# A change to a kernel

A Trainium2 kernel in raw Bass. Each change is traced through the code before it is run; then its result is given, and at the end why.

## The inputs

From the reference program:

~~~python
kernel_name = 'mk_gps_d2_gnn_r16_9e2c30'
~~~

The reference program's inputs, by name, type and shape:

~~~text
x: float32 [3125, 256]
src: int32 [100000]
dst: int32 [100000]
L0_gnn_Wq: float32 [2, 256, 256]
L0_gnn_Wk: float32 [2, 256, 256]
L0_gnn_Wv: float32 [2, 256, 256]
L0_gnn_Wo: float32 [2, 256, 256]
L0_gnn_ln_g: float32 [2, 256]
L0_gnn_ln_b: float32 [2, 256]
L0_gnn_w1: float32 [256, 1024]
L0_gnn_b1: float32 [1024]
L0_gnn_w2: float32 [1024, 256]
L0_gnn_b2: float32 [256]
L0_mix_w_qkv: float32 [768, 256, 5]
L0_mix_bn_gamma: float32 [768]
L0_mix_bn_beta: float32 [768]
L0_mix_w_dw: float32 [768, 1, 5]
L0_mix_w_pw: float32 [768, 32, 1]
L0_mix_w_res: float32 [256, 512, 1]
L0_mix_b_res: float32 [256]
L0_ffn_attention_mask: float32 [8, 1, 1, 256]
L0_ffn_wr: float32 [256, 1]
L0_ffn_br: float32 [1]
L0_ffn_w1: float32 [256, 1024]
L0_ffn_b1: float32 [1024]
L0_ffn_w2: float32 [1024, 256]
L0_ffn_b2: float32 [256]
L1_gnn_W: float32 [256, 256]
L1_mix_Wq: float32 [4, 256, 256]
L1_mix_Wk: float32 [4, 256, 256]
L1_mix_Wv: float32 [4, 256, 256]
L1_mix_Wo: float32 [4, 256, 256]
L1_mix_bo: float32 [4, 256]
L1_mix_ln1_g: float32 [4, 256]
L1_mix_ln1_b: float32 [4, 256]
L1_mix_W1: float32 [4, 256, 1024]
L1_mix_b1: float32 [4, 1024]
L1_mix_W2: float32 [4, 1024, 256]
L1_mix_b2: float32 [4, 256]
L1_mix_ln2_g: float32 [4, 256]
L1_mix_ln2_b: float32 [4, 256]
L1_ffn_W_gat: float32 [256, 16]
L1_ffn_att_src: float32 [4, 4]
L1_ffn_att_dst: float32 [4, 4]
L1_ffn_b_gat: float32 [16]
L1_ffn_ln_gamma: float32 [16]
L1_ffn_ln_beta: float32 [16]
L1_ffn_W1: float32 [4, 256, 512]
L1_ffn_b1: float32 [4, 512]
L1_ffn_W2: float32 [4, 512, 256]
L1_ffn_b2: float32 [4, 256]
L1_ffn_edge_index: int32 [2, 65536]
~~~

## The kernel

This version passes the check below. Parts that the changes do not touch are left out, as marked.

~~~python
from contextlib import ExitStack, contextmanager
import math
import numpy as np
import concourse.bass as bass
from concourse import mybir
F32 = mybir.dt.float32
I32 = mybir.dt.int32
ALU = mybir.AluOpType
ACT = mybir.ActivationFunctionType
AX = mybir.AxisListType.X
N, D, E = 3125, 256, 100000
P = 125
NT = N // P
ET = E // P
NV = 832
CH, CS = 16, NV // 16
HEADS, DK = 8, 32
SEQ = CS * P
GG = 4
GROUPS = NV // GG
# ... lines 21 to 30 left out
def phase(nc, g, *names):
    COUNT[0] += 1
    sems = [nc.alloc_semaphore(f"{n}_{COUNT[0]}") for n in names]
    with nc.Block() as block:
        yield block, dict(zip(names, sems))
    nc.clear_and_free_semaphores(sems)
    nc.all_engine_barrier()
# ... lines 38 to 44 left out
def before(eng, sem, t, unit=1, more=0, light=False):
    (eng.wait_ge if light else hold_on(eng))(sem, (t + 1) * unit + more)
def this(eng, sem, t, unit=1, more=0, light=False):
    (eng.wait_ge if light else hold_on(eng))(sem, (t + 2) * unit + more)
def landed(eng, sem, t, unit, light=False):
    (eng.wait_ge if light else hold_on(eng))(sem, (t + 1) * unit)
# ... lines 51 to 59 left out
def col(ap, t, width=1):
    return ap[:, bass.ds(t * width, width)]
def setup(nc, ctx):
    g = Names()
    arena = ctx.enter_context(nc.sbuf_tensor("arena", [128, 39104], F32))
    def view(off, size, parts=128):
        return arena[0:parts, off:off + size]
    g.view = view
    g.x = view(0, NT * D, P)
    g.h = view(6400, NT * D, P)
    g.b2 = view(12800, NT * D, P)
    g.b3 = view(19200, NT * D, P)
    g.b4 = view(25600, NT * D, P)
    g.b5 = view(32000, NT * D, P)
    g.sums = view(12800, NT * (D + 9), P)
    g.score = view(19430, NV * HEADS, P)
# ... lines 76 to 81 stand in the diff
    visit_rel = sb("visit_rel", [128, NV])
    g.srcv, g.dstv, g.relv = visit_src[0:P, :], visit_dst[0:P, :], visit_rel[0:P, :]
    EC = E2 // 128
    g.srcv_e, g.dstv_e, g.dlo = visit_src[:, 0:EC], visit_dst[:, 0:EC], visit_rel[:, 0:EC].bitcast(I32)
    g.wrow = sb("wrow", [1, NV], I32)
# ... lines 87 to 96 left out
    g.places = view(38400, E2 // 128).bitcast(I32)
# ... lines 98 to 106 left out
    g.ps = ctx.enter_context(nc.psum_tensor("ps", [128, 8, 512], F32))
    g.psT = g.ps[:, 0, 0:500]
# ... lines 109 to 111 left out
def constants(nc, g):
    with phase(nc, g, "made", "filled") as (block, s):
        it = g.view(0, 128).bitcast(I32)
        @block.gpsimd
        def _(pool):
            nc.gpsimd.iota(it, [[1, 128]], base=0, channel_multiplier=0).then_inc(s["made"], 1)
            nc.gpsimd.memset(g.ident[:, :], 0.0).then_inc(s["made"], 1)
            nc.gpsimd.memset(g.ones[:, :], 1.0).then_inc(s["made"], 1)
            nc.gpsimd.memset(g.unit[:, :], 1.0).then_inc(s["made"], 1)
            nc.gpsimd.memset(g.eps[:, :], 1e-5).then_inc(s["made"], 1)
            pool.wait_ge(s["made"], 5)
            nc.gpsimd.affine_select(out=g.ident[:, :], in_=g.ident[:, :], compare_op=ALU.not_equal, fill=1.0,
                                    base=0, pattern=[[-1, 128]], channel_multiplier=1).then_inc(s["filled"], 1)
        @block.vector
        def _(dve):
            dve.wait_ge(s["made"], 5)
            nc.vector.tensor_copy(g.iota[:, :], it).then_inc(s["filled"], 1)
def plan_visits(nc, g, src, dst, d):
# ... lines 130 to 132 left out
    v = g.view
    d0 = v(0, 8 * P, 100).bitcast(I32)
    last = v(1000, 8, 100)
# ... lines 136 to 159 left out
    with phase(nc, g, "loaded", "iotas", "step", "key_ready", "key_stored", "key_back", "tau_ready", "gathered",
               "made", "turned", "kept", "keys_stored", "keys_back", "stored", "pad_ready") as (block, s):
        @block.gpsimd
        def _(pool):
            nc.gpsimd.iota(thr_i, [[P, 24]], base=P, channel_multiplier=0).then_inc(s["iotas"], 1)
            nc.gpsimd.iota(tau_i, [[100, 8]], base=0, channel_multiplier=1).then_inc(s["iotas"], 1)
            nc.gpsimd.iota(vi, [[VP, VC]], base=0, channel_multiplier=1).then_inc(s["iotas"], 1)
            pool.wait_ge(s["tau_ready"], 1)
            for c in range(VC):
                at = bass.IndirectOffsetOnAxis(taui[:, c:c + 1], 0)
                nc.gpsimd.indirect_dma_start(gs[:, c * P:(c + 1) * P], None, src_rows, at).then_inc(s["gathered"], 16)
                nc.gpsimd.indirect_dma_start(gd[:, c * P:(c + 1) * P], None, dst_rows, at).then_inc(s["gathered"], 16)
        @block.sync
        def _(sp):
# ... lines 174 to 187 left out
            sp.dma_start(d.keys[8 + NV * P:16 + NV * P].rearrange("(a v) -> a v", a=1), pad).then_inc(s["keys_stored"], 16)
            sp.wait_ge(s["made"], 1)
            sp.dma_start(d.keys[8:8 + NV * P].rearrange("(c p e) -> p c e", c=VC, p=VP),
# ... lines 191 to 197 left out
        def _(dve):
# ... lines 199 to 203 left out
            step(V.tensor_copy(last, d0[:, P - 1:8 * P:P]))
# ... lines 205 to 208 left out
            step(V.tensor_tensor(c3, last.unsqueeze(2).to_broadcast([100, 8, 24]),
# ... lines 210 to 229 left out
            V.scalar_tensor_tensor(inn, df, 1.0, inn, ALU.add, ALU.mult).then_inc(s["made"], 1)
            for c in range(VC):
                dve.wait_ge(s["turned"], c + 1)
# ... lines 233 to 239 left out
            step(V.tensor_tensor(g.link, keys[:, 1:SEQ + 2], keys[:, 0:SEQ + 1], ALU.not_equal))
            V.tensor_scalar(g.link, g.link, -BIG, None, ALU.mult)
        @block.tensor
        def _(pe):
            pe.wait_ge(s["made"], 1)
            for c in range(VC):
                if c >= 2:
                    pe.wait_ge(s["kept"], c - 1)
                a, b = c * P, (c + 1) * P
                bank = g.ps[0:P, 2 * (c % 2), 0:512]
# ... lines 250 to 260 stand in the diff
        @block.sync
        def _(sp):
            sp.dma_start(out.rearrange("(t p) n -> p t n", p=P),
                         ap.rearrange("p (t n) -> p t n", t=NT)).then_inc(s["written"], 16)
            sp.wait_ge(s["written"], 16)
def layernorm(nc, g, x, out, scratch, gamma=None, beta=None):
# ... lines 267 to 273 left out
    with phase(nc, g, "step", "counted", "var_ready", "std_ready", "ready", "scaled", "loaded") as (block, s):
        if gamma is not None:
            @block.sync
            def _(sp):
                sp.dma_start(g.w1[0:P, 0:D], gamma.partition_broadcast(P)).then_inc(s["loaded"], 16)
                sp.dma_start(g.w1[0:P, D:2 * D], beta.partition_broadcast(P)).then_inc(s["loaded"], 16)
# ... lines 280 to 308 left out
        def _(act):
            act.wait_ge(s["var_ready"], 1)
            nc.scalar.activation(std, var, ACT.Sqrt, bias=g.eps[0:P, :], scale=1.0 / D).then_inc(s["std_ready"], 1)
            act.wait_ge(s["ready"], 1)
            with act.Fori(0, (NT - half) // 5) as i:
                for n in range(5):
                    t = i * 5 + (half + n)
                    nc.scalar.activation(col(out, t, D), col(x, t, D), ACT.Identity, bias=col(shift, t),
                                         scale=col(rstd, t)).then_inc(s["scaled"], 1)
def tile_pass(nc, g, src, nk, outs, loads, finish, scale=None, affine=None, hidden=None, bias=False, tables=None, row=None, side=None):
# ... lines 319 to 327 left out
    with phase(nc, g, "loaded", "staged", "turned", "fetched", "up_a", "up_b", "act_a", "act_b", "down",
# ... lines 329 to 332 left out
        def _(sp):
            for dst, dram in loads:
                sp.dma_start(dst, dram, allow_slow_non_contiguous=True).then_inc(s["loaded"], 16)
            if tables:
                n = 16 * len(tables)
                sp.sem_inc(s["written"], n)
                with sp.Fori(0, NT) as t:
                    this(sp, s["stored"], t)
                    for dram, ap in tables:
                        sp.dma_start(dram[bass.ds(t * P, P), :], ap).then_inc(s["written"], 16)
                this(sp, s["written"], NT - 1, n)
        @block.scalar
        def _(act):
# ... lines 346 to 350 left out
            def stage(t, u):
                kw = {} if scale is None else {"scale": col(scale, t)}
                nc.scalar.activation(stage_[u], src[:, bass.ds(t * (row or C), C)], ACT.Copy, **kw).then_inc(s["staged"], 1)
            def round_(t, u, ahead):
                if ahead:
                    this(act, s["turned"], t)
# ... lines 357 to 375 left out
        def _(pe):
            pe.sem_inc(s["turned"], 1)
# ... lines 378 to 380 left out
            def turn(t, u):
# ... lines 382 to 384 left out
                ins.then_inc(s["turned"], 1)
            def round_(t, u, last):
# ... lines 387 to 395 left out
                if not last:
# ... lines 397 to 414 left out
        def _(dve):
# ... lines 416 to 418 left out
            def fetch(t, u):
                this(dve, s["turned"], t)
# ... lines 421 to 427 left out
            def round_(t, u, last):
                if not last:
# ... lines 430 to 439 left out
def penalty_indices(nc, g, a):
    EC = E2 // 128
    sI, dI = g.view(19200, EC).bitcast(I32), g.view(19800, EC).bitcast(I32)
    sF, dF = g.view(20400, EC), g.view(21000, EC)
    ei = a["L1_ffn_edge_index"]
    with phase(nc, g, "loaded", "step") as (block, s):
        @block.sync
        def _(sp):
            sp.dma_start(sI, ei[0].rearrange("(p c) -> p c", p=128)).then_inc(s["loaded"], 16)
            sp.dma_start(dI, ei[1].rearrange("(p c) -> p c", p=128)).then_inc(s["loaded"], 16)
# ... lines 450 to 460 left out
def fill_penalties(nc, g, d):
    def side(block, s):
        fill = g.view(19200, N, P)
        @block.gpsimd
        def _(pool):
            nc.gpsimd.memset(fill, -BIG).then_inc(s["side_a"], 1)
            pool.wait_ge(s["side_a"], 1)
            for t in range(NT):
                nc.gpsimd.dma_start(d.pen[t * P * N:(t + 1) * P * N].rearrange("(p n) -> p n", p=P),
                                    fill).then_inc(s["side_b"], 16)
            pool.wait_ge(s["side_b"], 16 * NT)
    return side
def lift_penalties(nc, g, d, start, count):
    GS = 8
    def side(block, s):
        @block.gpsimd
        def _(pool):
            pool.sem_inc(s["side_a"], 1)
            with pool.Fori(0, count // GS) as i:
                nc.gpsimd.tensor_copy(g.place_ix[:, :], g.places[:, bass.ds(i * GS + start, GS)]).then_inc(s["side_a"], 1)
                this(pool, s["side_a"], i)
                for j in range(GS):
                    nc.gpsimd.indirect_dma_start(d.pen.rearrange("(n o) -> n o", o=1),
                                                 bass.IndirectOffsetOnAxis(g.place_ix[:, j:j + 1], 0), g.zero[:, :], None,
# ... lines 485 to 487 left out
def add_into(ps, dst, coef, width=D):
# ... lines 489 to 497 left out
def mlp(nc, g, src, w1, b1, w2, b2, func, dst, coef, affine=None, scale=None, extra=(), side=None):
# ... lines 499 to 501 left out
    loads = [(w3(g.w1, 2, H), split_k(w1, 2)), (w3(g.w2, nj, D), split_k(w2, nj)),
             (g.vec[:, 0:nj], b1.rearrange("(j p) -> p j", p=128)),
             (g.brow[:, :], b2.rearrange("(a n) -> a n", a=1))] + list(extra)
    tile_pass(nc, g, src, 2, [(mm_weights(g.w2, D), down)], loads, add_into(down, dst, coef),
              scale=scale, hidden=(H, func), bias=True, affine=affine, side=side)
def groups(i, c):
    return i * RC + c, i * 2 + c // 2, c % 2
def one_hots(nc, g, oh, k):
# ... lines 510 to 525 stand in the diff
        def _(pool):
            with pool.Fori(0, GROUPS // RC) as i:
                for c in range(RC):
                    hold(pool, used[c % 2], i * 2 + c // 2 + 1)
                    nc.gpsimd.tensor_copy(ix[:, c * GG:(c + 1) * GG],
                                          g.srcv[:, bass.ds(i * (RC * GG) + c * GG, GG)]).then_inc(s["indexed"], 1)
                    hold(pool, s["indexed"], i * RC + c + 1)
# ... lines 533 to 538 stand in the diff
                act.sem_inc(q_, 1)
            with act.Fori(0, GROUPS // RC) as i:
                for c in range(RC):
                    k, r, u = groups(i, c)
                    this(act, turned[u], r, light=True)
                    nc.scalar.copy(ohT[u].rearrange("p (j n) -> p j n", j=GG), psT[u]).then_inc(kept[u], 1)
        @block.tensor
        def _(pe):
            for q_ in turned + picked:
                pe.sem_inc(q_, 1)
            def turn(r, u):
                this(pe, hot[u], r, light=True)
                for j in range(GG):
                    ins = nc.tensor.transpose(psT[u][:, j, :], oh[u][:, j * P:(j + 1) * P], g.ident[0:P, 0:P])
                ins.then_inc(turned[u], 1)
            def pick(k, r, u):
                this(pe, kept[u], r)
                before(pe, used[u], r, more=1)
                for j in range(GG):
                    tile = pe.value_load(g.wrow[0:1, bass.ds(k * GG + j, 1)], min_val=0, max_val=NT - 1)
                    ins = nc.tensor.matmul(psQ[u][:, j, :], ohT[u][:, j * P:(j + 1) * P], q[:, bass.ds(tile * D, D)],
                                           start=True, stop=True)
                ins.then_inc(picked[u], 1)
            def round_(i, c, last):
                k, r, u = groups(i, c)
                if not last:
# ... lines 565 to 571 left out
                round_(GROUPS // RC - 1, c, c == RC - 1)
        @block.vector
        def _(dve):
            for q_ in used + used + hot + [s["reduced"]]:
# ... lines 576 to 589 stand in the diff
            for k in range(2):
                one_hots(nc, g, oh[k], k).then_inc(hot[k], 1)
            with dve.Fori(0, GROUPS // RC - 1) as i:
                for c in range(RC):
# ... lines 594 to 596 left out
def segment_softmax(nc, g):
    sc4 = g.score.rearrange("p (c s h) -> p c s h", c=CH, s=CS)
    with ExitStack() as ctx:
# ... lines 600 to 608 left out
        with phase(nc, g, "staged", "turned", "kept") as (block, s):
            @block.vector
            def _(dve):
                dve.sem_inc(s["staged"], 1)
                with dve.Fori(0, CS) as i:
                    before(dve, s["turned"], i)
                    nc.vector.tensor_copy(st.rearrange("p (c h) -> p c h", c=CH),
                                          sc4[:, :, bass.ds(i, 1), :].rearrange("p c s h -> p c (s h)")).then_inc(s["staged"], 1)
            @block.tensor
            def _(pe):
                pe.sem_inc(s["turned"], 1)
                with pe.Fori(0, CS) as i:
                    this(pe, s["staged"], i)
                    before(pe, s["kept"], i)
                    nc.tensor.transpose(psA, st, g.ident[0:P, 0:P]).then_inc(s["turned"], 1)
            @block.scalar
            def _(act):
                act.sem_inc(s["kept"], 1)
                with act.Fori(0, CS) as i:
                    this(act, s["turned"], i)
                    nc.scalar.copy(col(g.scan, i, P), psA).then_inc(s["kept"], 1)
        with phase(nc, g, "step", "put", "rowed", "carried", "turned_back") as (block, s):
# ... lines 631 to 633 left out
            def _(dve):
                V = nc.vector
                step = Steps(dve, s["step"])
                for n in range(2):
                    if n == 0:
                        dst, data, link = fwd, g.scan, g.link[:, 0:SEQ]
                        end = SEQ - 1
                    else:
                        dst, data, link = g.scan[:, ::-1], fwd[:, ::-1], g.link[:, 1:SEQ + 1][:, ::-1]
                        end = 0
                    step(V.tensor_reduce(ends[:, 0:1], g.link[:, n:SEQ + n], AX, ALU.min))
                    step(V.tensor_tensor_scan(dst, link, data, -BIG, ALU.add, ALU.max))
# ... lines 646 to 663 left out
                    if n == 0:
                        step(V.tensor_tensor_scan(fwd, link, data, init[:, :], ALU.add, ALU.max))
                    else:
                        step(V.tensor_tensor_scan(dst, link, data, init[:, :], ALU.add, ALU.max))
            @block.tensor
            def _(pe):
                for n in range(2):
                    pe.wait_ge(s["put"], n + 1)
                    nc.tensor.transpose(psR[:, 0:128], ends[:, 0:1], g.ident[:, :])
                    nc.tensor.transpose(psR[:, 128:256], ends[:, 1:2], g.ident[:, :]).then_inc(s["rowed"], 1)
                    pe.wait_ge(s["carried"], n + 1)
                    nc.tensor.matmul(psC, rows[0:1, 384:512], g.ones[0:1, 0:1], start=True, stop=True).then_inc(s["turned_back"], 1)
        with phase(nc, g, "staged", "turned", "kept", "maxed") as (block, s):
# ... lines 677 to 679 left out
            def _(act):
                act.sem_inc(s["staged"], 1)
                with act.Fori(0, CS) as i:
                    before(act, s["turned"], i)
                    nc.scalar.copy(st2, col(g.scan, i, P)).then_inc(s["staged"], 1)
            @block.tensor
            def _(pe):
                pe.sem_inc(s["turned"], 1)
                with pe.Fori(0, CS) as i:
                    this(pe, s["staged"], i)
                    before(pe, s["kept"], i)
                    nc.tensor.transpose(psB, st2, g.ident[:, :]).then_inc(s["turned"], 1)
            @block.vector
            def _(dve):
                dve.sem_inc(s["kept"], 1)
                with dve.Fori(0, CS) as i:
                    this(dve, s["turned"], i)
                    sl = sc4[:, :, bass.ds(i, 1), :].rearrange("p c s h -> p c (s h)")
                    nc.vector.tensor_tensor(sl, sl, psB.rearrange("p (c h) -> p c h", c=CH), ALU.subtract).then_inc(s["kept"], 1)
        with phase(nc, g, "done") as (block, s):
            @block.scalar
            def _(act):
                nc.scalar.activation(g.score, g.score, ACT.Exp, scale=1.0 / math.sqrt(DK)).then_inc(s["done"], 1)
# ... lines 703 to 708 stand in the diff
    oh = [w[0:P, W:W + GG * P] for w in (g.w1, g.w2)]
    ix = g.ht[0:P, 0:RC * GG].bitcast(I32)
    names = [f"got{c}" for c in range(RC)] + [f"{n}{u}" for n in ("made", "summed") for u in range(2)]
    with phase(nc, g, "indexed", "zeroed", "side", "added", *names) as (block, s):
        got = [s[f"got{c}"] for c in range(RC)]
        made, summed = ([s[f"{n}{u}"] for u in range(2)] for n in ("made", "summed"))
        freed = made if weighted else summed
        m2, s2 = (1, 0) if weighted else (0, 1)
        @block.gpsimd
        def _(pool):
            with pool.Fori(0, GROUPS // RC) as i:
                for c in range(RC):
                    hold(pool, freed[c % 2], i * 2 + c // 2 + 1)
                    nc.gpsimd.tensor_copy(ix[:, c * GG:(c + 1) * GG],
                                          g.srcv[:, bass.ds(i * (RC * GG) + c * GG, GG)]).then_inc(s["indexed"], 1)
                    hold(pool, s["indexed"], i * RC + c + 1)
                    for j in range(c * GG, (c + 1) * GG):
                        nc.gpsimd.indirect_dma_start(ring[:, j * D:(j + 1) * D], None, table,
                                                     bass.IndirectOffsetOnAxis(ix[:, j:j + 1], 0)).then_inc(got[c], 16)
        @block.scalar
        def _(act):
            if weighted:
                act.wait_ge(s["zeroed"], 2)
                with act.Fori(0, GROUPS // RC) as i:
                    for c in range(RC):
                        k, r, u = groups(i, c)
                        before(act, summed[u], r, more=s2)
                        nc.scalar.copy(ms[u][:, :, D:D + HEADS],
                                       g.score[:, bass.ds(k * (GG * HEADS), GG * HEADS)]
                                       .rearrange("p (j h) -> p j h", j=GG)).then_inc(s["side"], 1)
# ... lines 739 to 751 stand in the diff
                ins = one_hots(nc, g, oh[u], k)
                if weighted:
                    landed(dve, got[c], i, 16 * GG, light=True)
                    wide = [P, GG, HEADS, DK]
                    ins = V.tensor_tensor(ms[u][:, :, 0:D].rearrange("p j (h d) -> p j h d", h=HEADS),
                                          ring[:, c * GG * D:(c + 1) * GG * D].rearrange("p (j h d) -> p j h d", j=GG, h=HEADS),
                                          g.score[:, bass.ds(k * (GG * HEADS), GG * HEADS)]
                                          .rearrange("p (j h) -> p j h", j=GG).unsqueeze(3).to_broadcast(wide), ALU.mult)
                ins.then_inc(made[u], 1)
            def add(k, r, u):
                tiles = [dve.value_load(g.wrow[0:1, bass.ds(k * GG + j, 1)], min_val=0, max_val=NT - 1) for j in range(GG)]
# ... lines 763 to 769 stand in the diff
                if not first:
                    k, r, u = groups(i, c)
                    add(k - 1, r - 1 + u, 1 - u)
            R = GROUPS // RC
            for c in range(RC):
                round_(0, c, c == 0)
            with dve.Fori(1, R) as i:
# ... lines 777 to 782 stand in the diff
                pe.sem_inc(q, 1 + s2)
            with pe.Fori(0, GROUPS // RC) as i:
                for c in range(RC):
                    k, r, u = groups(i, c)
                    this(pe, made[u], r, more=m2, light=True)
                    if weighted:
                        pe.wait_ge(s["side"], k + 1)
                    else:
                        landed(pe, got[c], i, 16 * GG, light=True)
                    for j in range(GG):
                        rows = ms[u][:, j, 0:ncol] if weighted else ring[:, (c * GG + j) * D:(c * GG + j + 1) * D]
                        ins = nc.tensor.matmul(g.ps[0:P, GG * u + j, 0:ncol], oh[u][:, j * P:(j + 1) * P], rows,
# ... lines 795 to 800 left out
def mix(nc, g, xn, x, w_qkv, gamma, beta, w_dw, w_pw, w_res, b_res):
# ... lines 802 to 805 left out
    S3 = g.b2.rearrange("p (t n) -> p t n", t=NT)
    with phase(nc, g, "step", "squared", "summed", "rooted", "ready", "logged") as (block, s):
        @block.scalar
        def _(act):
            nc.scalar.activation(g.b2, xn, ACT.Square).then_inc(s["squared"], 1)
            act.wait_ge(s["summed"], 1)
            nc.scalar.activation(nq, n2, ACT.Sqrt).then_inc(s["rooted"], 1)
            act.wait_ge(s["ready"], 1)
            nc.scalar.activation(za, n2, ACT.Ln, bias=1.0, scale=1.0)
            nc.scalar.activation(zb, n2, ACT.Ln, bias=1.0, scale=-1.0).then_inc(s["logged"], 1)
# ... lines 816 to 828 left out
    H1T = g.view(19200, 6 * N)
# ... lines 830 to 832 left out
    psT = g.psT[:, 0:2 * P].rearrange("p (k r) -> p k r", r=P)
    hT = g.ht[:, 0:2 * P].rearrange("p (k r) -> p k r", r=P)
    with phase(nc, g, "loaded", "staged", "turned", "fetched", "made", "kept") as (block, s):
        @block.sync
        def _(sp):
            sp.dma_start(w3(g.w1, 2, MIX), split_k(w_qkv[2], 2)).then_inc(s["loaded"], 16)
        @block.scalar
        def _(act):
            act.sem_inc(s["staged"], 1)
            with act.Fori(0, NT) as t:
                before(act, s["turned"], t)
                nc.scalar.activation(g.stage[:, 0:D], col(xn, t, D), ACT.Copy, scale=col(s1, t)).then_inc(s["staged"], 1)
        @block.tensor
        def _(pe):
            pe.sem_inc(s["turned"], 1)
            pe.sem_inc(s["made"], 1)
            pe.wait_ge(s["loaded"], 16)
            with pe.Fori(0, NT) as t:
                this(pe, s["staged"], t)
                for k in range(2):
                    ins = nc.tensor.transpose(psT[:, k, :], g.stage[:, k * 128:(k + 1) * 128], g.ident[0:P, 0:P])
                ins.then_inc(s["turned"], 1)
# ... lines 855 to 861 left out
                ins.then_inc(s["made"], 1)
        @block.vector
        def _(dve):
            dve.sem_inc(s["fetched"], 1)
            dve.sem_inc(s["kept"], 1)
            with dve.Fori(0, NT) as t:
                this(dve, s["turned"], t)
                before(dve, s["made"], t)
                nc.vector.tensor_copy(hT, psT).then_inc(s["fetched"], 1)
                this(dve, s["made"], t)
                nc.vector.tensor_copy(H3[:, 0:4, bass.ds(t * P, P)], psA)
                nc.vector.tensor_copy(H3[:, 4:6, bass.ds(t * P, P)], psB).then_inc(s["kept"], 1)
# ... lines 874 to 877 left out
    with phase(nc, g, "loaded", "zeroed", "placed", "step", "means", "squares", "rooted", "ready", "done") as (block, s):
        @block.sync
        def _(sp):
            for a, b in ((gb, gamma), (bb, beta), (dw, w_dw[2])):
                sp.dma_start(a, b.rearrange("(j p) -> p j", p=128), allow_slow_non_contiguous=True).then_inc(s["loaded"], 16)
            sp.dma_start(brw, b_res.partition_broadcast(P)).then_inc(s["loaded"], 16)
            sp.dma_start(w3(g.w2, 4, D), split_k(w_res, 4)).then_inc(s["loaded"], 16)
            sp.wait_ge(s["zeroed"], 1)
            for q in range(4):
                sp.dma_start(BD[32 * q:32 * q + 32, :, 32 * q:32 * q + 32], w_pw[q]).then_inc(s["placed"], 16)
        @block.scalar
        def _(act):
            act.wait_ge(s["means"], 1)
            for j in range(6):
                ins = nc.scalar.activation(g.view(12800, N), H3[:, j, :], ACT.Square, bias=nmean[:, j:j + 1],
# ... lines 893 to 902 left out
        def _(dve):
            V = nc.vector
            step = Steps(dve, s["step"])
            V.memset(g.w1[:, 0:MIX], 0.0).then_inc(s["zeroed"], 1)
# ... lines 907 to 918 left out
    FT = g.b2
# ... lines 920 to 923 left out
    with ExitStack() as ctx:
# ... lines 925 to 935 left out
        with phase(nc, g, "taken", "turned", "sq1", "nn1", "sq2", "nn2", "cat_ready", "sq3", "nn3", "out_ready",
                   "oturned", "ofetched", "made", "kept", "step") as (block, s):
            @block.tensor
            def _(pe):
                for q in (s["turned"], s["oturned"], s["made"]):
                    pe.sem_inc(q, 1)
                with pe.Fori(0, NT) as t:
# ... lines 943 to 949 left out
                    ins.then_inc(s["turned"], 1)
# ... lines 951 to 958 left out
                    ins.then_inc(s["made"], 1)
            @block.scalar
            def _(act):
                for q in (s["sq1"], s["nn1"], s["sq2"], s["nn2"], s["sq3"], s["nn3"], s["ofetched"]):
                    act.sem_inc(q, 1)
                with act.Fori(0, NT) as t:
                    this(act, s["turned"], t)
# ... lines 966 to 980 left out
            def _(dve):
# ... lines 982 to 984 left out
                with dve.Fori(0, NT) as t:
                    step = Steps(dve, s["step"], t, PER)
                    before(dve, s["made"], t)
                    V.tensor_copy(hjT, H3[:, :, bass.ds(t * P, P)]).then_inc(s["taken"], 1)
# ... lines 989 to 1009 left out
                    this(dve, s["made"], t)
# ... lines 1011 to 1014 left out
    with phase(nc, g, "squared", "summed", "rooted", "tanhed", "step") as (block, s):
        @block.scalar
        def _(act):
            nc.scalar.activation(sq, FT, ACT.Square).then_inc(s["squared"], 1)
            act.wait_ge(s["summed"], 1)
            nc.scalar.activation(nq, n2, ACT.Sqrt).then_inc(s["rooted"], 1)
            act.wait_ge(s["rooted"], 1)
            nc.scalar.activation(za, nq, ACT.Tanh).then_inc(s["tanhed"], 1)
# ... lines 1023 to 1035 left out
def vector_phase(nc, g, program):
    with phase(nc, g, "step") as (block, s):
        @block.vector
        def _(dve):
            program(nc.vector, Steps(dve, s["step"]))
def graph_attention_layer(nc, g, d, Wq, Wk, Wv, Wo, gam, bet, first):
    ps = [[g.ps[0:P, 2 + m + 3 * u, 0:D] for u in range(2)] for m in range(3)]
    wts = [g.w1[:, 0:512], g.w1[:, 512:1024], g.w1[:, 1024:1536]]
    def split(V, t, u):
        V.tensor_copy(col(g.b2, t, D), ps[0][u])
        for m in (1, 2):
            ins = V.tensor_copy(g.o[:, m * D:(m + 1) * D], ps[m][u])
        return ins
# ... lines 1049 to 1055 stand in the diff
    Z3 = S3[:, :, D:D + 9]
    def normalise(V, step):
        if first:
            step(V.tensor_scalar(g.coef[:, 0:NT], Z3[:, :, 8], 0.0, None, ALU.is_gt))
# ... lines 1060 to 1068 left out
    if first:
        with phase(nc, g, "rooted", "step") as (block, s):
            @block.scalar
            def _(act):
                nc.scalar.activation(g.coef[:, 2 * NT:3 * NT], g.coef[:, NT:2 * NT], ACT.Sqrt).then_inc(s["rooted"], 1)
            @block.vector
            def _(dve):
                step = Steps(dve, s["step"])
                dve.wait_ge(s["rooted"], 1)
                step(nc.vector.reciprocal(g.dinv[:, :], g.coef[:, 2 * NT:3 * NT]))
                step(nc.vector.tensor_tensor(g.dinv[:, :], g.dinv[:, :], g.coef[:, 0:NT], ALU.mult))
# ... lines 1080 to 1082 left out
    layernorm(nc, g, g.h, g.h, g.b2, gam, bet)
def routed_ffn(nc, g, a, d):
    xn, x = g.h, g.x
    layernorm(nc, g, x, xn, g.b2)
# ... lines 1087 to 1093 left out
    wrow = g.view(19200, N, P)
    junk = g.view(22400, N, P)
    tri = g.view(25600, P, P)
    tri2 = g.view(25800, P, P)
    X3 = lambda b: b.rearrange("p (t n) -> p t n", t=NT)
    with phase(nc, g, "loaded", "step", "turned", "rowed", "stored", "back", "tri") as (block, s):
        @block.sync
        def _(sp):
            sp.dma_start(wr, a["L0_ffn_wr"].rearrange("n o -> (n o)").partition_broadcast(P)).then_inc(s["loaded"], 16)
            sp.dma_start(br, a["L0_ffn_br"].partition_broadcast(P)).then_inc(s["loaded"], 16)
            sp.wait_ge(s["rowed"], 1)
            sp.dma_start(d.rowa.rearrange("(t p) -> t p", p=P), g.o[0:NT, 0:P]).then_inc(s["stored"], 16)
            sp.wait_ge(s["stored"], 16)
            sp.dma_start(wrow, d.rowa.partition_broadcast(P)).then_inc(s["back"], 16)
        @block.gpsimd
        def _(pool):
            nc.gpsimd.memset(tri, 1.0).then_inc(s["tri"], 1)
            pool.wait_ge(s["tri"], 1)
            nc.gpsimd.affine_select(out=tri, in_=tri, compare_op=ALU.is_gt, fill=0.0, base=0, pattern=[[-1, P]],
                                    channel_multiplier=1).then_inc(s["tri"], 1)
        @block.tensor
        def _(pe):
            pe.wait_ge(s["turned"], 1)
            nc.tensor.transpose(g.ps[0:NT, 0, 0:P], wt, g.ident[0:P, 0:P]).then_inc(s["turned"], 1)
        @block.vector
        def _(dve):
# ... lines 1120 to 1122 left out
            step(V.tensor_tensor(X3(g.b2), X3(xn), wr.unsqueeze(1).to_broadcast([P, NT, D]), ALU.mult))
            step(V.tensor_reduce(wt, X3(g.b2), AX, ALU.add))
            V.tensor_scalar(wt, wt, br, None, ALU.add).then_inc(s["turned"], 1)
            dve.wait_ge(s["turned"], 2)
# ... lines 1127 to 1145 left out
def graph_convolution(nc, g, a, d):
    layernorm(nc, g, g.x, g.h, g.b2)
    ps = [g.ps[0:P, 4 + u, 0:D] for u in range(2)]
# ... lines 1149 to 1152 left out
    edge_sums(nc, g, d.q, g.b2, False)
    def add(V, step):
        A3 = g.b2.rearrange("p (t n) -> p t n", t=NT)
        step(V.tensor_tensor(A3, A3, g.dinv[:, :].unsqueeze(2).to_broadcast([P, NT, D]), ALU.mult))
        step(V.tensor_tensor(g.x, g.x, g.b2, ALU.add))
    vector_phase(nc, g, add)
def linear_attention(nc, g, a, d, l):
    y, xh = g.h, g.b5
    q, k, v = g.b2, g.b3, g.b4
    layernorm(nc, g, y, xh, q)
    ps = [[g.ps[0:P, 2 + m + 3 * u, 0:D] for u in range(2)] for m in range(3)]
# ... lines 1164 to 1174 left out
    S = float(DK) ** -0.25
# ... lines 1176 to 1182 left out
    with phase(nc, g, "step", "kcol", "kturn", "kmax", "krow", "ksub", "qsub", "kexp", "qexp", "side_a", "side_b") as (block, s):
# ... lines 1184 to 1214 left out
        def _(act):
            act.wait_ge(s["qsub"], 1)
            nc.scalar.activation(q, q, ACT.Exp, scale=S).then_inc(s["qexp"], 1)
            act.wait_ge(s["ksub"], 1)
            nc.scalar.activation(k, k, ACT.Exp, scale=S).then_inc(s["kexp"], 1)
            act.wait_ge(s["kexp"], 1)
# ... lines 1221 to 1226 left out
    with phase(nc, g, "masked", "zeroed", "made", "step", "ready", "loaded", "fused", "staged", "read") as (block, s):
        @block.sync
        def _(sp):
            sp.dma_start(w3(g.w2, 2, D), split_k(a["L1_mix_Wo"][l], 2)).then_inc(s["loaded"], 16)
        @block.gpsimd
        def _(pool):
            nc.gpsimd.memset(hd, 0.0).then_inc(s["masked"], 1)
            pool.wait_ge(s["masked"], 1)
            for b in range(4):
                nc.gpsimd.memset(hd[32 * b:32 * b + 32, 32 * b:32 * b + 32], 1.0).then_inc(s["masked"], 1)
        @block.scalar
        def _(act):
            act.sem_inc(s["staged"], 1)
            with act.Fori(0, NT // TS) as t:
                before(act, s["read"], t)
                nc.scalar.copy(vst, col(v, t, TS * D)).then_inc(s["staged"], 1)
        @block.tensor
        def _(pe):
            pe.sem_inc(s["read"], 1)
            pe.wait_ge(s["zeroed"], 1)
# ... lines 1247 to 1250 left out
            with pe.Fori(0, NT // TS) as t:
                this(pe, s["staged"], t)
                for n in range(TS):
                    for c in range(2):
                        kt = k[:, bass.ds(t * (TS * D) + n * D + c * 128, 128)]
# ... lines 1256 to 1263 left out
            ins.then_inc(s["made"], 1)
# ... lines 1265 to 1270 left out
        def _(dve):
            V = nc.vector
            step = Steps(dve, s["step"])
            V.memset(g.o[0:1, 0:128], 0.0).then_inc(s["zeroed"], 1)
            dve.wait_ge(s["masked"], 5)
            dve.wait_ge(s["made"], 1)
# ... lines 1277 to 1286 left out
def transformer(nc, g, a, d):
    y = g.h
    for l in range(4):
        linear_attention(nc, g, a, d, l)
        layernorm(nc, g, y, g.b5, g.b2)
# ... lines 1292 to 1299 left out
def experts(nc, g, a, d):
    xn, x = g.h, g.x
    layernorm(nc, g, x, xn, g.b2)
    H, EX = 4, 4
    small = g.view(12800, 6400, P)
# ... lines 1305 to 1307 left out
    ps = [g.ps[0:P, 4 + u, 0:16] for u in range(2)]
# ... lines 1309 to 1318 left out
    arow = g.view(19200, 4 * N, P)
    pen = [g.view(31700 + 3200 * b, N, P) for b in range(2)]
    with phase(nc, g, "loaded", "step", "table", "stored") as (block, s):
# ... lines 1322 to 1345 left out
    sI = g.view(31700, EC).bitcast(I32)
    dI = g.view(32300, EC).bitcast(I32)
    sF, dF = g.view(32900, EC), g.view(33500, EC)
    srcI, dstI = g.srcv_e, g.dstv_e
    ei = a["L1_ffn_edge_index"]
    with phase(nc, g, "loaded", "step") as (block, s):
        @block.sync
        def _(sp):
            sp.dma_start(sI, ei[0].rearrange("(p c) -> p c", p=128)).then_inc(s["loaded"], 16)
            sp.dma_start(dI, ei[1].rearrange("(p c) -> p c", p=128)).then_inc(s["loaded"], 16)
# ... lines 1356 to 1370 left out
    with phase(nc, g, "loaded", "pen0", "pen1", "used0", "used1") as (block, s):
        lp, us = [s["pen0"], s["pen1"]], [s["used0"], s["used1"]]
        @block.sync
        def _(sp):
            for h in range(H):
                sp.dma_start(arow[:, h * N:(h + 1) * N], d.arow[h * N:(h + 1) * N].partition_broadcast(P)).then_inc(s["loaded"], 16)
            for t in range(NT):
                if t >= 2:
                    sp.wait_ge(us[t % 2], H * (t // 2))
                sp.dma_start(pen[t % 2], d.pen[t * P * N:(t + 1) * P * N].rearrange("(p n) -> p n", p=P)).then_inc(lp[t % 2], 16)
# ... lines 1381 to 1396 left out
    with phase(nc, g, "step", "shifted", "expd", "table", "stored") as (block, s):
# ... lines 1398 to 1413 left out
        def _(act):
            act.wait_ge(s["shifted"], 1)
            nc.scalar.activation(wself, lk, ACT.Exp).then_inc(s["expd"], 1)
            act.wait_ge(s["expd"], 1)
        @block.sync
        def _(sp):
            sp.wait_ge(s["table"], 1)
            sp.dma_start(d.dtab.rearrange("(t p) c -> p t c", p=P), D3).then_inc(s["stored"], 16)
            sp.wait_ge(s["stored"], 16)
    GB, NB = 8, 25
    def buffers(u):
        v = lambda off, n: g.view(19200 + 6000 * u + off, n)
# ... lines 1426 to 1439 left out
    ALLD = g.view(31700, NB * 20)
    sets = [f"{n}{u}" for n in ("gathered", "raw", "expd", "made", "summed", "step") for u in range(2)]
    names = ["zeroed", "indexed", "final", "copied", "stored", "back", "red"] + sets
    with phase(nc, g, *names) as (block, s):
        gathered, raw, expd, made, summed, stepped = ([s[f"{n}{u}"] for u in range(2)]
                                                      for n in ("gathered", "raw", "expd", "made", "summed", "step"))
        @block.gpsimd
        def _(pool):
            with pool.Fori(0, EC // (2 * GB)) as i:
                for u, b in enumerate(bufs):
                    before(pool, made[u], i)
                    c = i * (2 * GB) + u * GB
                    nc.gpsimd.tensor_copy(b.ix[:, 0:GB], srcI[:, bass.ds(c, GB)]).then_inc(s["indexed"], 1)
                    nc.gpsimd.tensor_copy(b.ix[:, GB:2 * GB], dstI[:, bass.ds(c, GB)]).then_inc(s["indexed"], 1)
                    hold(pool, s["indexed"], i * 4 + 2 * (u + 1))
                    for j in range(GB):
                        nc.gpsimd.indirect_dma_start(b.rows[:, j, :], None, d.tab,
                                                     bass.IndirectOffsetOnAxis(b.ix[:, j:j + 1], 0)).then_inc(gathered[u], 16)
                        nc.gpsimd.indirect_dma_start(b.drows[:, j, :], None, d.dtab,
                                                     bass.IndirectOffsetOnAxis(b.ix[:, GB + j:GB + j + 1], 0)).then_inc(gathered[u], 16)
        @block.scalar
        def _(act):
            for q in expd:
                act.sem_inc(q, 1)
            with act.Fori(0, EC // (2 * GB)) as i:
                for u, b in enumerate(bufs):
                    this(act, raw[u], i)
                    nc.scalar.activation(b.pay[:, :, 16:20], b.ee, ACT.Exp).then_inc(expd[u], 1)
        @block.vector
        def _(dve):
            V = nc.vector
            V.memset(g.o[0:1, 0:500], 0.0).then_inc(s["zeroed"], 1)
            V.tensor_copy(loF, g.dlo)
            V.tensor_copy(hiF, g.dhi).then_inc(s["zeroed"], 1)
            dve.wait_ge(s["zeroed"], 2)
            for q in raw + made:
                dve.sem_inc(q, 1)
            with dve.Fori(0, EC // (2 * GB)) as i:
                for u, b in enumerate(bufs):
# ... lines 1479 to 1485 left out
                    for j in range(GB):
                        V.tensor_scalar(b.ohl[j], g.iota[:, :], loF[:, bass.ds(c + j, 1)], None, ALU.is_equal)
                    step(V.tensor_tensor(b.ohh, g.iota[:, 0:NB].unsqueeze(1).to_broadcast([128, GB, NB]),
                                         hiF[:, bass.ds(c, GB)].unsqueeze(2).to_broadcast([128, GB, NB]), ALU.is_equal))
# ... lines 1490 to 1500 left out
                    ins.then_inc(made[u], 1)
# ... lines 1502 to 1506 left out
            own = g.view(32300, NT * 20, P).rearrange("p (t c) -> p t c", c=20)
# ... lines 1508 to 1514 left out
        def _(pe):
            for q in summed:
                pe.sem_inc(q, 1)
            pe.wait_ge(s["zeroed"], 1)
            nc.tensor.matmul(total, g.o[0:1, 0:128], g.o[0:1, 0:500], start=True, stop=False, skip_group_check=True)
            with pe.Fori(0, EC // (2 * GB)) as i:
                for u, b in enumerate(bufs):
                    this(pe, made[u], i)
# ... lines 1523 to 1528 left out
        def _(sp):
            sp.wait_ge(s["copied"], 1)
            sp.dma_start(d.agg.rearrange("(t p) c -> p t c", p=128), ALLD.rearrange("p (t c) -> p t c", c=20)).then_inc(s["stored"], 16)
            sp.wait_ge(s["stored"], 16)
            sp.dma_start(A3, d.agg[0:N, :].rearrange("(t p) c -> p t c", p=P)).then_inc(s["back"], 16)
# ... lines 1534 to 1544 left out
    with phase(nc, g, "loaded", "lowset", "step", "var", "std", "shifted", "expd") as (block, s):
        @block.sync
        def _(sp):
            for n, b in enumerate((a["L1_ffn_b_gat"], a["L1_ffn_ln_gamma"], a["L1_ffn_ln_beta"])):
                sp.dma_start(par[:, 16 * n:16 * n + 16], b.partition_broadcast(P)).then_inc(s["loaded"], 16)
        @block.gpsimd
        def _(pool):
            nc.gpsimd.memset(lower, 0.0).then_inc(s["lowset"], 1)
            pool.wait_ge(s["lowset"], 1)
            for n in range(1, EX):
                nc.gpsimd.memset(lower[:, n * EX:n * EX + n], 1.0).then_inc(s["lowset"], 1)
        @block.scalar
        def _(act):
            act.wait_ge(s["var"], 1)
            nc.scalar.activation(q1, v1, ACT.Sqrt, bias=g.eps[0:P, :], scale=1.0 / 16).then_inc(s["std"], 1)
            act.wait_ge(s["shifted"], 1)
            nc.scalar.activation(ex, scr, ACT.Exp).then_inc(s["expd"], 1)
# ... lines 1562 to 1606 left out
            step(V.tensor_reduce(m1, e3, AX, ALU.add))
            step(V.reciprocal(r1, m1))
            step(V.tensor_tensor(gate.rearrange("p (e t) -> p t e", e=EX), e3, r1.unsqueeze(2).to_broadcast([P, NT, EX]), ALU.mult))
    for e in range(EX):
        mlp(nc, g, xn, a["L1_ffn_W1"][e], a["L1_ffn_b1"][e], a["L1_ffn_W2"][e], a["L1_ffn_b2"][e], ACT.Gelu, x,
            gate[:, e * NT:(e + 1) * NT])
STOP = 99
def gps_program(nc, a, out):
    d = Names()
    def dram(name, shape, dt=F32):
        return nc.dram_tensor(name, shape, dt, kind="Internal").ap()
    d.key, d.w, d.keys = dram("key", [ET]), dram("w", [NV], I32), dram("keys", [NV * P + 16])
    d.q, d.k, d.v = dram("q_rows", [N, D]), dram("k_rows", [N, D]), dram("v_rows", [N, D])
    d.rowa, d.arow = dram("rowa", [N]), dram("arow", [4 * N])
    d.pen, d.tab, d.dtab, d.agg = dram("pen", [N * N]), dram("tab", [N, 20]), dram("dtab", [N, 8]), dram("agg", [25 * 128, 20])
    d.links = dram("links", [128, SEQ + 1])
    with ExitStack() as ctx:
        g = setup(nc, ctx)
        EC = E2 // 128
        g.loF, g.hiF = g.view(35300, EC), g.view(34700, EC)
        constants(nc, g)
        plan_visits(nc, g, a["src"], a["dst"], d)
        if STOP > 0:
            with phase(nc, g, "loaded") as (block, s):
                @block.sync
                def _(sp):
                    sp.dma_start(g.x.rearrange("p (t n) -> p t n", t=NT), a["x"].rearrange("(t p) n -> p t n", p=P)).then_inc(s["loaded"], 16)
                    sp.wait_ge(s["loaded"], 16)
            layernorm(nc, g, g.x, g.h, g.b2)
# ... lines 1636 to 1645 stand in the diff
            graph_attention_layer(nc, g, d, a["L0_gnn_Wq"][l], a["L0_gnn_Wk"][l], a["L0_gnn_Wv"][l], a["L0_gnn_Wo"][l],
                                  a["L0_gnn_ln_g"][l], a["L0_gnn_ln_b"][l], l == 0)
            if STOP == 3:
                return dump(nc, g, g.h, out)
        mlp(nc, g, g.h, a["L0_gnn_w1"], a["L0_gnn_b1"], a["L0_gnn_w2"], a["L0_gnn_b2"], ACT.Relu, g.x, g.unit)
        if STOP == 4:
            return dump(nc, g, g.x, out)
        routed_ffn(nc, g, a, d)
        if STOP == 5:
            return dump(nc, g, g.x, out)
        graph_convolution(nc, g, a, d)
        if STOP == 6:
# ... lines 1658 to 1660 left out
        if STOP == 7:
# ... lines 1662 to 1693 left out
~~~

## The check

Each version is built for the chip and then run in the instruction-level simulator with its race detector on. The run must end, and the outputs must be finite and agree with the reference within bounds. A version can fail by a data race, a semaphore race, a deadlock, NaN or inf, wrong values, a read of memory that it has not written, or a refusal by the build. The simulator fills memory that was never written with NaN and refuses most reads of bytes that still belong to an earlier tile.

## Change 1, to the kernel above

~~~diff
--- before.py
+++ after.py
@@ -76,6 +76,7 @@
     g.scan = view(26088, SEQ)
     g.link = view(32592, SEQ + 1)
     g.fwd = view(12800, SEQ)
+    g.acc2 = view(30184, NT * (D + 9), P)
     def sb(name, shape, dt=F32):
         return ctx.enter_context(nc.sbuf_tensor(name, shape, dt))
     visit_src, visit_dst = sb("visit_src", [128, NV], I32), sb("visit_dst", [128, NV], I32)
@@ -250,11 +251,11 @@
                 nc.tensor.transpose(bank[:, 0:VP], sf[:, a:b], g.ident[0:VP, 0:VP])
                 nc.tensor.transpose(bank[:, 128:128 + VP], df[:, a:b], g.ident[0:VP, 0:VP])
                 nc.tensor.transpose(bank[:, 256:256 + VP], rel[:, a:b], g.ident[0:VP, 0:VP]).then_inc(s["turned"], 1)
-def spill(nc, g, links, out):
+def spill(nc, g, links):
     with phase(nc, g, "moved") as (block, s):
         @block.sync
         def _(sp):
-            sp.dma_start(links if out else g.link, g.link if out else links).then_inc(s["moved"], 16)
+            sp.dma_start(links, g.link).then_inc(s["moved"], 16)
             sp.wait_ge(s["moved"], 16)
 def dump(nc, g, ap, out):
     with phase(nc, g, "written") as (block, s):
@@ -510,16 +511,16 @@
     wide = [P, GG, P]
     return nc.vector.tensor_tensor(oh.rearrange("p (j n) -> p j n", j=GG), g.iota[0:P, 0:P].unsqueeze(1).to_broadcast(wide),
                                    g.relv[:, bass.ds(k * GG, GG)].unsqueeze(2).to_broadcast(wide), ALU.is_equal)
-def edge_scores(nc, g, q, k_table):
+def edge_scores(nc, g, q, k_table, links):
     ring = g.scan[0:P, 0:RC * GG * D]
     oh = [g.w1[0:P, u * GG * P:(u + 1) * GG * P] for u in range(2)]
     ohT = [g.w1[0:P, (2 + u) * GG * P:(3 + u) * GG * P] for u in range(2)]
     pr = [g.h1[0:P, 0:GG * D], g.w2[0:P, 0:GG * D]]
     ix = g.ht[0:P, 0:RC * GG].bitcast(I32)
-    psQ = [g.ps[0:P, GG * u:GG * (u + 1), 0:D] for u in range(2)]
-    psT = [g.ps[0:P, GG * u:GG * (u + 1), D:D + P] for u in range(2)]
+    psQ = [g.ps[0:P, 2 * u:2 * u + 2, :].rearrange("p b (j n) -> p (b j) n", j=2) for u in range(2)]
+    psT = [g.ps[0:P, 4 + u, 0:GG * P].rearrange("p (j n) -> p j n", j=GG) for u in range(2)]
     names = [f"got{c}" for c in range(RC)] + [f"{n}{u}" for n in ("hot", "turned", "kept", "picked", "used") for u in range(2)]
-    with phase(nc, g, "indexed", "reduced", *names) as (block, s):
+    with phase(nc, g, "indexed", "reduced", "linked", *names) as (block, s):
         got = [s[f"got{c}"] for c in range(RC)]
         hot, turned, kept, picked, used = ([s[f"{n}{u}"] for u in range(2)] for n in ("hot", "turned", "kept", "picked", "used"))
         @block.gpsimd
@@ -533,6 +534,10 @@
                     for j in range(c * GG, (c + 1) * GG):
                         nc.gpsimd.indirect_dma_start(ring[:, j * D:(j + 1) * D], None, k_table,
                                                      bass.IndirectOffsetOnAxis(ix[:, j:j + 1], 0)).then_inc(got[c], 16)
+        @block.sync
+        def _(sp):
+            sp.dma_start(g.link, links).then_inc(s["linked"], 16)
+            sp.wait_ge(s["linked"], 16)
         @block.scalar
         def _(act):
             for q_ in kept:
@@ -576,14 +581,15 @@
                 dve.sem_inc(q_, 1)
             def round_(i, c, last):
                 k, r, u = groups(i, c)
+                if not last:
+                    this(dve, turned[u], r, light=True)
+                    one_hots(nc, g, oh[u], k + 2).then_inc(hot[u], 1)
                 landed(dve, got[c], i, 16 * GG, light=True)
                 this(dve, picked[u], r, light=True)
                 hold(dve, s["reduced"], k + 1)
                 nc.vector.tensor_tensor(pr[u].rearrange("p (j n) -> p j n", j=GG),
                                         ring[:, c * GG * D:(c + 1) * GG * D].rearrange("p (j n) -> p j n", j=GG),
                                         psQ[u], ALU.mult).then_inc(used[u], 1)
-                if not last:
-                    one_hots(nc, g, oh[u], k + 2).then_inc(hot[u], 1)
                 this(dve, used[u], r, more=1)
                 nc.vector.tensor_reduce(g.score[:, bass.ds(k * (GG * HEADS), GG * HEADS)],
                                         pr[u].rearrange("p (m d) -> p m d", d=DK), AX, ALU.add).then_inc(s["reduced"], 1)
@@ -703,6 +709,7 @@
                 act.wait_ge(s["done"], 1)
 def edge_sums(nc, g, table, acc, weighted):
     ncol = D + 9 if weighted else D
+    accs = [acc, g.acc2[:, 0:NT * ncol]]
     W = GG * (D + 9)
     ring = (g.scan if weighted else g.score)[0:P, 0:RC * GG * D]
     ms = [w[0:P, 0:W].rearrange("p (j n) -> p j n", j=GG) for w in (g.w1, g.w2)]
@@ -739,13 +746,14 @@
         @block.vector
         def _(dve):
             V = nc.vector
-            V.memset(acc, 0.0).then_inc(s["zeroed"], 1)
+            V.memset(accs[0], 0.0)
+            V.memset(accs[1], 0.0).then_inc(s["zeroed"], 1)
             if weighted:
                 for u in range(2):
                     ins = V.memset(ms[u][:, :, D:D + 9], 1.0)
                 ins.then_inc(s["zeroed"], 1)
             dve.wait_ge(s["zeroed"], 2 if weighted else 1)
-            for q in made + (made if weighted else []) + [s["added"]]:
+            for q in made + (made if weighted else []) + [s["added"]] * 2:
                 dve.sem_inc(q, 1)
             def make(i, c):
                 k, r, u = groups(i, c)
@@ -763,7 +771,8 @@
                 this(dve, summed[u], r, more=s2, light=True)
                 for j, tile in enumerate(tiles):
                     dve.wait_ge(s["added"], k * GG + (j + 1))
-                    V.tensor_tensor(acc[:, bass.ds(tile * ncol, ncol)], acc[:, bass.ds(tile * ncol, ncol)],
+                    at = accs[j % 2][:, bass.ds(tile * ncol, ncol)]
+                    V.tensor_tensor(at, at,
                                     g.ps[0:P, GG * u + j, 0:ncol], ALU.add).then_inc(s["added"], 1)
             def round_(i, c, first):
                 make(i, c)
@@ -777,6 +786,8 @@
                 for c in range(RC):
                     round_(i, c, False)
             add(GROUPS - 1, GROUPS // 2 - 1, 1)
+            dve.wait_ge(s["added"], NV + 2)
+            V.tensor_tensor(acc, acc, accs[1], ALU.add)
         @block.tensor
         def _(pe):
             for q in summed:
@@ -1049,7 +1060,7 @@
     tile_pass(nc, g, g.h, 2, [(mm_weights(wts[m], D), ps[m]) for m in range(3)],
               [(w3(wts[m], 2, D), split_k(w, 2)) for m, w in enumerate((Wq, Wk, Wv))], split,
               tables=[(tb, g.o[:, m * D:(m + 1) * D]) for m, tb in ((1, d.k), (2, d.v))])
-    edge_scores(nc, g, g.b2, d.k)
+    edge_scores(nc, g, g.b2, d.k, d.links)
     segment_softmax(nc, g)
     edge_sums(nc, g, d.v, g.sums, True)
     S3 = g.sums.rearrange("p (t c) -> p t c", c=D + 9)
@@ -1636,10 +1647,9 @@
         if STOP == 1:
             return dump(nc, g, g.h, out)
         if STOP > 1:
-            spill(nc, g, d.links, True)
+            spill(nc, g, d.links)
             mix(nc, g, g.h, g.x, a["L0_mix_w_qkv"], a["L0_mix_bn_gamma"], a["L0_mix_bn_beta"], a["L0_mix_w_dw"], a["L0_mix_w_pw"],
                 a["L0_mix_w_res"], a["L0_mix_b_res"])
-            spill(nc, g, d.links, False)
         if STOP == 2:
             return dump(nc, g, g.x, out)
         for l in range(2):
~~~

### Trace

1. The hunks in order.
- setup: `g.acc2 = view(30184, NT * (D + 9), P)`, arena columns 30184 to 36809.
- `spill`: now only stores `g.link` to `links`.
- `edge_scores`: new `links` argument; psQ moves to banks 0-1 / 2-3 and psT to bank 4 / 5; semaphore "linked" added.
- `edge_scores`: a sync block loads `g.link`.
- `edge_scores`, DVE: `one_hots(k + 2)` moves ahead of the product, behind a new wait on `turned[u]`.
- `edge_sums`: `accs` pair; second memset; "added" starts at 2; adds alternate by `j % 2`; closing wait and merging add.
- Callers: `edge_scores(..., d.links)`; the spill back after `mix` is gone.

2. Arena map. SEQ = 52*125 = 6500. `g.sums` is 12800..19425, `g.score` 19430..26086, `g.scan` 26088..32588, `g.link` 32592..39093. The RC definition is left out, but `i * RC + c` with `i * 2 + c // 2` fits only RC = 4. The weighted ring is then 26088 + 4*4*256 = 30184, exclusive. Does acc2 touch the ring? It begins exactly at 30184, so they meet without overlap, and its end, 36809, is below 39104.

3. acc2 covers the scan tail and link columns 32592..36809. Who still needs them? In the weighted pass only `g.scan[.., 0:4096]` is read, and `segment_softmax` finished in earlier phases, separated by `nc.all_engine_barrier()`. Link is next read by layer 1's softmax; between them, layer 1's `edge_scores` runs `sp.dma_start(g.link, links)` over all 128 partitions. After layer 1 no printed line reads `g.link`.

4. First load of link: `spill(nc, g, d.links)` stores it before `mix` and waits for `moved` at 16, so DRAM is written and landed. `mix` may destroy the SBUF copy, but layer 0's `edge_scores` restores it before softmax. Does the load race inside its phase? Its range is 32592..39093. q is `g.b2` (12800..19200), score ends at 26086, the ring at 30184; w1, w2, h1 and ht have their allocation lines left out, but link had to survive their use across layer 0 in the passing kernel. `sp.wait_ge(s["linked"], 16)` covers the complete increment, which the Trainium skill's DMA page gives as the point where all data has landed. The phase ends after that wait.

5. Unweighted call, from `graph_convolution`: acc is b2, 12800..19200; ring is `g.score` columns 19430..23526; acc2 slice is 6400 wide, 30184..36584, over parts of b4 and b5. Is anything there live? The later inputs of `graph_convolution` are `g.b2`, `g.dinv` and `g.x`. `g.loF`/`g.hiF` (34700 up) fall inside it, but `linear_attention` rewrites b5 later, and `experts` fills loF and hiF from `g.dlo` and `g.dhi`. `g.places` at 38400 is above the slice. Lines 1149-1152 are not printed and are not used for the verdict.

6. psQ shapes. `g.ps[0:P, 2u:2u+2, :]` has strides 512 and 1 with counts 2 and 512; splitting into j = 2, n = 256 and merging (b j) gives stride 256, count 4, shape [125, 4, 256]. Each matmul writes 256 fp32, wholly inside one bank. Two in a bank each use start=True: the second clears bits, not data, and nothing accumulates, so the first product stays. psT[u] is 4*125*4 = 2000 bytes, inside the 2048 of bank 4 + u.

7. Bank conflicts. DVE reads banks 0-3, ACT reads 4-5, and PE writes both kinds. `pick` for round r waits `before(pe, used[u], r, more=1)`, that is r + 2. `used` starts at 2, so it needs r products, those of rounds 0..r-1. Bank pair u is free. For psT[u], turn(k+2) against ACT's copy of k: pick(k) waits `kept[u]` at r + 2, so copy k is finished once pick(k) goes.

8. Is turn(k+2) after pick(k) on PE? The PE lines 565-571 are partly left out. In the kernel before the change, hot for k+2 was raised only after DVE waited on `picked[u]` for k; had turn(k+2) stood before pick(k), that kernel would deadlock. PE's body is not changed, so pick(k) is first. Per the Trainium skill's TensorE page, MATMULs start and complete in program order. ACT, after `turned[u]` for k+2, therefore overwrites ohT[u] only after pick(k) read it.

9. The moved `one_hots`. At k = 0 DVE waits `this(dve, turned[0], 0)` = 2; turned starts at 1, so turn(0) is complete and has read oh[0]. Then oh[0] takes group 2 and hot[0] goes from 2 to 3. PE waits 3 for r = 1. At k = 100, r = 50: turned wait 52, hot becomes 53 and turn r = 51 waits 53. Final rounds: the DVE tail is left out, but the same `last` flag guards both versions. Cycle? turn(k) needs hot(k), given two DVE rounds earlier, and picks before it need products of still earlier rounds. No cycle appears. The product's RAW into the reduction still waits `used[u]` at r + 3 = 2 + r + 1 increments.

10. Zeroing. The memset of `accs[0]` has no increment; the one of `accs[1]` gives zeroed 1, and the weighted ms memset 2. VectorE is strict FIFO by the skill's PSUM page, and the semaphore belongs to an engine instruction issued later, so the DVE wait covers both fills before any add. ACT's `zeroed` threshold of 2 still matches.

11. The adds, n = 4k + j. Before, added started at 1 and wait n + 1 meant n completed. Now it starts at 2: n = 0 waits 1; n = 1 waits 2; n = 2 waits 3, so add 0 is done; n = 400 waits 401, so 399 adds (0..398) are done. Only n - 1 may be in flight. Is it on the same accumulator? GG is even, so `j % 2` equals n % 2 and n - 1 is on the other array, even where j goes 3 to 0. The same-tile RAW is with n - 2, complete.

12. PSUM reuse in `edge_sums`: PE's matmuls for k wait `made[u]`, raised by make(k), which follows add(k-2) on DVE. That add already had its last member unwaited; now two members can be in flight, but both precede the instruction carrying `made` in the FIFO.

13. Ending: 2 + 832 = 834, and `wait_ge(s["added"], NV + 2)` is 834, reachable and exact. The merge reads two fp32 SBUF arrays on partitions 0..124, same widths (6625 or 6400), no overlap, legal on VectorE. It has no increment; the next reader is across the block's end and the barrier. `g.link`'s final scaling in `plan_visits` ends its block likewise before the spill DMA, which passes the detector, so block end does order such work. Count column 8 is summed over both halves, giving the same integers.

14. Weighing. No fault was found. The riskiest access is the early overwrite of oh[u], closed by `this(dve, turned[u], r, light=True)`, together with the relaxed adds, closed by `j % 2` against a start of 2. Remaining doubt lies in unseen lines around live arena columns. The expected result is a clean run with values differing only by summation order.

Verdict before the run: it passes the check (chance of passing: 90 in 100).

### Result

The version passed the check.

## Why change 1 passed

A near version failed with a data race:

~~~text
PsumBankConflict: PSUM bank conflict (core 0): DVE READ(ps) and the earlier PE WRITE(ps) both use PSUM bank 0, partitions 0-31, and nothing orders them: the earlier instruction is PE instruction #1087 and engine DVE is only synchronized with PE instructions through #1086.
Prior Instruction I-1890 :  PE Matmult wait:S[hot0_12]>=R[PE_tmp_1887] out=[dt.float32@ps_set+256:[[4096, 125], [1, 125]]] in=[dt.float32@ident_set:[[128, 125], [1, 125]], dt.float32@w1_set:[[2048, 125], [1, 125]]] start_tensor_calc=True stop_tensor_calc=True is_transpose=True tile_size=(128, 128) tile_position=(0, 0) 
[cut]
~~~

From that version to this one:

~~~diff
--- before.py
+++ after.py
@@ -518,6 +518,6 @@
     pr = [g.h1[0:P, 0:GG * D], g.w2[0:P, 0:GG * D]]
     ix = g.ht[0:P, 0:RC * GG].bitcast(I32)
-    psQ = [g.ps[0:P, GG * u:GG * (u + 1), 0:D] for u in range(2)]
-    psT = [g.ps[0:P, GG * u:GG * (u + 1), D:D + P] for u in range(2)]
+    psQ = [g.ps[0:P, 2 * u:2 * u + 2, :].rearrange("p b (j n) -> p (b j) n", j=2) for u in range(2)]
+    psT = [g.ps[0:P, 4 + u, 0:GG * P].rearrange("p (j n) -> p j n", j=GG) for u in range(2)]
     names = [f"got{c}" for c in range(RC)] + [f"{n}{u}" for n in ("hot", "turned", "kept", "picked", "used") for u in range(2)]
     with phase(nc, g, "indexed", "reduced", "linked", *names) as (block, s):
@@ -1622,5 +1622,5 @@
         mlp(nc, g, xn, a["L1_ffn_W1"][e], a["L1_ffn_b1"][e], a["L1_ffn_W2"][e], a["L1_ffn_b2"][e], ACT.Gelu, x,
             gate[:, e * NT:(e + 1) * NT])
-STOP = 3
+STOP = 99
 def gps_program(nc, a, out):
     d = Names()
~~~

The easiest break is the early `one_hots(nc, g, oh[u], k + 2).then_inc(hot[u], 1)`. It used to follow the product on DVE, so `hot[u]` also told PE that the read of psQ for group k was over. It now comes before the product, so PE may run `turn` for k + 2 while DVE still reads `psQ[u]`. No semaphore forbids that overlap, so only disjoint banks make it safe. psQ takes banks 0-1 or 2-3, and psT takes bank `4 + u`.

The near version kept psT at columns `D:D + P` of psQ's own banks. Its message names that pair: a PE transpose waiting on `hot0_12`, writing at offset 256 in bank 0, against a DVE read of `ps`. The columns are disjoint, but the bank is shared. The deciding rule is in the message and in the Trainium skill's PSUM page: two engines may not touch one bank and quadrant unordered.

In the kernel before the change, the shared layout was protected by the old place of `one_hots`, after the product. The earlier increment needs its own guard for oh[u], which is `this(dve, turned[u], r, light=True)`. PE writes psQ again only after `before(pe, used[u], r, more=1)`. Behaviour on a chip is not run.

The trace in hindsight. The forecast was right. Steps 6 and 7 decided it, by placing psQ in banks 0-3 and psT in 4-5. They never name the pair that this separation protects, `turn` for k + 2 against DVE's product of k. Step 7 tests PE against the earlier products and against ACT, and step 14 ranks the overwrite of oh[u] highest. Step 4 leans on the unprinted allocations of w1, w2, h1 and ht, step 5 leaves out lines 1149-1152, step 8 infers PE's order from the earlier kernel, and step 9 leaves the DVE tail unseen. The result settles those doubts for the simulator only.

To carry over. When a producer's increment is moved ahead of a PSUM read that used to precede it, list what the waiting engine, and any engine that waits for it in turn, may now read or write in PSUM during that read, and check that its banks or quadrants, not only its columns, differ from those being read, unless another wait orders the two.
